# A change to a kernel

A Trainium2 kernel in raw Bass. Each change is traced through the code before it is run; then its result is given, and at the end why.

## The inputs

From the reference program:

~~~python
kernel_name = 'mk_xattn_ffn_d4_seqx_r8_c213b9'
~~~

The reference program's inputs, by name, type and shape:

~~~text
x: float32 [32, 64, 128]
ctx_1024: float32 [32, 64, 128]
_lenS2: int32 [32]
mask_BxS2_bk0: bool [32, 64]
L0_xattn_igate_w: float32 [4, 384]
L0_xattn_igate_b: float32 [4]
L0_xattn_fgate_w: float32 [4, 384]
L0_xattn_fgate_b: float32 [4]
L0_xattn_out_w: float32 [128]
L0_ffn_router_w: float32 [8, 128]
L0_ffn_w1: float32 [8, 256, 128]
L0_ffn_b1: float32 [8, 256]
L0_ffn_w2: float32 [8, 128, 256]
L0_ffn_b2: float32 [8, 128]
L1_xattn_Wq: float32 [128, 1024]
L1_xattn_Wk: float32 [128, 1024]
L1_xattn_Wv: float32 [128, 1024]
L1_xattn_Wo: float32 [1024, 128]
L1_xattn_q_norm_w: float32 [64]
L1_xattn_k_norm_w: float32 [64]
L1_ffn_gate_w: float32 [8, 128]
L1_ffn_up_w: float32 [8, 128, 128]
L1_ffn_up_b: float32 [8, 128]
L1_ffn_down_w: float32 [8, 128, 128]
L1_ffn_down_b: float32 [8, 128]
L1_ffn_sh_up_w: float32 [128, 128]
L1_ffn_sh_up_b: float32 [128]
L1_ffn_sh_down_w: float32 [128, 128]
L1_ffn_sh_down_b: float32 [128]
L2_xattn_sa_wq: float32 [128, 1024]
L2_xattn_sa_wk: float32 [128, 1024]
L2_xattn_sa_wv: float32 [128, 1024]
L2_xattn_sa_wo: float32 [1024, 128]
L2_xattn_sa_bo: float32 [128]
L2_xattn_ca_wq: float32 [128, 1024]
L2_xattn_ca_wk: float32 [128, 1024]
L2_xattn_ca_wv: float32 [128, 1024]
L2_xattn_ca_wo: float32 [1024, 128]
L2_xattn_ca_bo: float32 [128]
L2_xattn_ln1_g: float32 [128]
L2_xattn_ln1_b: float32 [128]
L2_xattn_ln2_g: float32 [128]
L2_xattn_ln2_b: float32 [128]
L2_xattn_ln3_g: float32 [128]
L2_xattn_ln3_b: float32 [128]
L2_xattn_fc1_w: float32 [128, 512]
L2_xattn_fc1_b: float32 [512]
L2_xattn_fc2_w: float32 [512, 128]
L2_xattn_fc2_b: float32 [128]
L2_ffn_ternary_weight: int32 [128, 128]
L2_ffn_bias: float32 [128]
L2_ffn_act_scale: float32 []
L3_xattn_Wq: float32 [128, 128]
L3_xattn_bq: float32 [128]
L3_xattn_Wk: float32 [128, 128]
L3_xattn_bk: float32 [128]
L3_xattn_Wv: float32 [128, 128]
L3_xattn_bv: float32 [128]
L3_xattn_Wo: float32 [128, 128]
L3_xattn_bo: float32 [128]
L3_ffn_W_in: float32 [128, 512]
L3_ffn_b_in: float32 [512]
L3_ffn_W_out: float32 [512, 128]
L3_ffn_b_out: float32 [128]
~~~

## The kernel

This version passes the check below. Parts that the changes do not touch are left out, as marked.

~~~python
from contextlib import ExitStack
import concourse.bass as bass
from concourse import mybir
F32 = mybir.dt.float32
I32 = mybir.dt.int32
U32 = mybir.dt.uint32
U8 = mybir.dt.uint8
ALU = mybir.AluOpType
ACT = mybir.ActivationFunctionType
AX = mybir.AxisListType.X
ABSMAX = bass.bass_isa.ReduceOp.absmax
P = 128
B, S, D = 32, 64, 128
T = B * S
TILES = T // P
PAIRS = TILES // 2
PT = 2 * P
# ... lines 18 to 23 left out
SECTIONS = [
# ... lines 25 to 31 left out
    ("l3_wq", 128), ("l3_wk", 128), ("l3_wv", 128), ("l3_wo", 128), ("l3_qkvb", 3),
    ("l3_in", 512), ("l3_inb", 4), ("l3_out", 512),
]
WIDTH = sum(n for _, n in SECTIONS)
# ... lines 36 to 43 stand in the diff
            e: before.base[e] + before.per[e] * before.reps for e in "av"}) if before else (0, {"a": BUMP, "v": BUMP})
# ... lines 45 to 50 stand in the diff
        return self._emptied(self.reps - 1, j, 0)
    def filled(self, p, name):
        return p * len(self.units) + (self.filled0 + self.names.index(name) + 1)
    def _emptied(self, p, j, back):
        e = self.units[j][1]
        order = sum(1 for _, k in self.units[:j + 1] if k == e)
        return self.sems[e], p * self.per[e] + (self.base[e] + order - back * self.per[e])
    def emptied(self, p, name):
        return self._emptied(p, self.names.index(name), 0)
    def emptied_before(self, p, name):
# ... lines 61 to 66 stand in the diff
        return self._emptied(p, last, 1)
def build_program(nc, wpack, x_in, ctxT_in, rows_in, moeb_in, lens_in, mask_in, tern_in, scale_in, out,
                  layers=8):
    es = ExitStack()
    with es:
# ... lines 72 to 76 left out
        wcol, at = {}, 0
# ... lines 78 to 80 left out
        def w(name):
            a, n = wcol[name]
            return W[:, a:a + n]
        x_all = sb("x_all", [P, TILES, D])
        xT_all = sb("xT_all", [P, T])
        ctxT_all = sb("ctxT_all", [P, T])
# ... lines 87 to 89 left out
        rows = sb("rows", [P, len(ROWS), D])
        moeb = sb("moeb", [9, 2, D])
        ternw = sb("ternw", [P, D])
        ident = sb("ident", [P, P])
# ... lines 94 to 103 left out
        work = sb("work", [P, 12288])
# ... lines 105 to 115 left out
        headmask8 = sb("headmask8", [P, 8])
# ... lines 117 to 122 left out
        ones = sb("ones", [1, P])
        amax = sb("amax", [P, 16])
        eps = sb("eps", [P, 1])
        big = es.enter_context(nc.psum_tensor("banks", [P, 8, 512], F32))
        def bank(i):
            return big[:, i, :]
        ybank = bank(6)[:, 0:PT].rearrange("p (u d) -> p u d", u=2)
# ... lines 130 to 138 left out
        def cols(ap2, p):
            return ap2[:, bass.ds(PT * p, PT)]
# ... lines 141 to 148 left out
        banks_filled = sem("banks_filled")
        act_emptied = sem("act_emptied")
        dve_emptied = sem("dve_emptied")
# ... lines 152 to 154 left out
        xt_stored = sem("xt_stored")
        staged = sem("staged")
        inputs_used = sem("inputs_used")
        var_ready = sem("var_ready")
        rstd_ready = sem("rstd_ready")
        gates_merged = sem("gates_merged")
        out_ready = sem("out_ready")
# ... lines 162 to 169 stand in the diff
        first.units = []
        first.per = {"a": 0, "v": 0}
        scans = [[(f"arg{p}", "a"), (f"qa{p}", "v"), (f"qb{p}", "v")] for p in range(PAIRS)]
        lstm = stage(scans[0] + sum(((scans[p + 1] if p + 1 < PAIRS else []) + [(f"n{p}", "v")] for p in range(PAIRS)),
                                    []), 1, shift=4)
# ... lines 175 to 187 left out
        scores4 = [(f"s{u}{half}", "v") for u in range(2) for half in range(2)]
        values4 = [(f"v{c}", "a") for c in range(4)]
        moe0 = stage([])
        moe0.body = stage(moe_units(False), PAIRS - 1)
# ... lines 192 to 197 left out
        att1.pro = moe0.last
        att1.body = stage(scores4 + queries8 + [("sums", "a")] + turned4 + scaling8[0:4] + mixed4 + scaling8[4:8]
                          + values4, PAIRS - 1)
        att1.epi = stage(scores4 + turned4 + mixed4, 1)
# ... lines 202 to 204 left out
        moe1.pro = stage([("route", "v")], 1)
        moe1.body = stage([("route", "v"), ("combT", "a")] + ups5 + spreads4, PAIRS - 1)
        moe1.epi = stage([("combT", "a")] + ups5 + spreads4, 1)
# ... lines 208 to 215 left out
        def closed(s):
            s.tail = stage(turned4 + [("last_" + n, k) for n, k in mixed4], 1)
# ... lines 218 to 220 left out
        closed(satt)
        carried(catt)
        closed(catt)
# ... lines 224 to 235 stand in the diff
                8: [hid3, out3]}
        run = [s for k in range(layers + 1) for s in plan[k]]
        weight_group = {lstm: 0, moe0: 1, att1: 2, moe1: 3}
        class Handoff:
            def __init__(self, name, n):
                self.sem, self.n = sem(name), n
            def at(self, p, k):
                return self.sem, p * self.n + k
# ... lines 244 to 274 left out
        def take_root(g, s, p, k):
            take_root_of(g, root(s, p, k), main)
# ... lines 277 to 282 left out
        def turn_normed(pe, g, read=None):
            pe.wait_ge(xn_ready, g)
            pe.wait_ge(xt_stored, g)
            for u in range(2):
                ins = pe.transpose(xtbank[:, u * P:(u + 1) * P], xn[:, u, :], ident[:])
                if read and u == 0:
                    ins.then_inc(read, 1)
            ins.then_inc(xt_filled, 1)
        settled = sem("settled")
        def settle(pe):
            pe.sem_inc(settled, 1)
        def store_turned(act, g, p):
            act.wait_ge(xt_filled, g + BUMP)
            act.activation(cols(xT_all, p), xtbank, ACT.Copy).then_inc(xt_stored, 1)
        def g_of(s, p):
            return p + PAIRS * stages_run.index(s)
# ... lines 299 to 301 left out
        def before(eng, p):
            return eng.snap((p + (PAIRS - 1)) & (PAIRS - 1))
# ... lines 304 to 413 left out
        def first_scalar(act):
            act.preload_act_table_set("natural_log_exp_and_others")
            for p in range(PAIRS):
                act.wait_ge(xt_filled, p + 1 + BUMP)
                act.activation(cols(xT_all, p), turn_banks[p % 2], ACT.Copy).then_inc(xt_stored, 1)
# ... lines 419 to 423 left out
        def first_tensor(pe):
            gw = w("gates").rearrange("p (k g d h) -> p k g d h", k=3, g=2, d=2)
            def gates(p):
                pe.wait_ge(xt_stored, p + 2)
# ... lines 428 to 459 left out
        def lstm_tensor(pe):
            s = lstm
            def values(p):
                if p:
                    pe.wait_ge(*v_taken.at(p - 1, 1))
                for u in range(2):
                    c = PT * p + P * u
                    ins = pe.matmul(v_bank[:, u * P:(u + 1) * P], ctxT_all[:, c:c + P], lstm_center, start=True,
                                    stop=True)
                ins.then_inc(v_filled.sem, 1)
# ... lines 470 to 495 left out
            def heads(p):
# ... lines 497 to 530 left out
        def lstm_scalar(act):
            s = lstm
            def values(p):
                act.wait_ge(*v_filled.at(p, 1))
                act.activation(lstm_v[p % 2][:, :, 0:32], v_bank.rearrange("p (g e) -> p g e", e=32), ACT.Copy) \
                    .then_inc(v_taken.sem, 1)
# ... lines 537 to 568 left out
        def lstm_vector(v, opening):
# ... lines 570 to 596 left out
            def scale(p):
# ... lines 598 to 650 left out
        def lstm_pool(g):
# ... lines 652 to 659 left out
            def spread(p):
# ... lines 661 to 885 left out
        def moe_shared(s):
# ... lines 887 to 1006 left out
            def vector_steps(v):
# ... lines 1008 to 1040 left out
                def scale(ring, i, k):
# ... lines 1042 to 1102 left out
        sm = work[:, 6144:8192].rearrange("p (u n) -> p u n", u=2)
        pT = work[:, 8192:10240].rearrange("p (u c t) -> p u c t", u=2, c=8)
        oT = work[:, 10240:12288].rearrange("p (u c t) -> p u c t", u=2, c=8)
        mxs = small[:, 0:32].rearrange("p (u g) -> p u g", u=2)
        rs = small[:, 32:64].rearrange("p (u g) -> p u g", u=2)
        def soft_in(v, s, i, p, u, neg, h):
# ... lines 1109 to 1135 left out
            act.activation(sm[:, u, :], sm[:, u, :], ACT.Exp, scale=scale).then_inc(h["exp"].sem, 1)
# ... lines 1137 to 1145 left out
        def probs_turned(pe, s, i, p, u, ready):
            pe.wait_ge(*ready.at(p, u + 1))
            for half in range(2):
                name = f"p{u}{half}"
                pe.wait_ge(*s.bank_free(i, name))
                for c in range(4):
                    ins = pe.transpose(bank(s.bank(name))[:, c * P:(c + 1) * P],
                                       sm[:, u, 512 * half + c * P:512 * half + (c + 1) * P], ident[:])
                ins.then_inc(banks_filled, 1)
        def store_probs(act, s, i, u, pT=pT):
            for half in range(2):
                act.wait_ge(banks_filled, s.filled(i, f"p{u}{half}"))
                act.activation(pT[:, u, 4 * half:4 * half + 4, :].rearrange("p c t -> p (c t)"),
                               bank(s.bank(f"p{u}{half}")), ACT.Copy).then_inc(act_emptied, 1)
        def attention(tag, s, wq, wk, wv, wo, group, neg, end):
# ... lines 1161 to 1164 left out
            scale = 64.0 ** -0.5
            wq, wk, wv = (w(n).rearrange("p (c f) -> p c f", f=P) for n in (wq, wk, wv))
            wo = w(wo).rearrange("p (c f) -> p c f", f=D)
            vv, pT, oT = (work[:, 2048 * k:2048 * k + 2048] for k in range(3))
            vv = vv.rearrange("p (u n) -> p u n", u=2)
            pT, oT = (t.rearrange("p (u c t) -> p u c t", u=2, c=8) for t in (pT, oT))
# ... lines 1171 to 1193 left out
            def emptied_before(ring, i, name):
                if isinstance(i, int):
                    return s.pro.emptied(0, name)
                return ring.emptied_before(i, name)
# ... lines 1198 to 1256 left out
            def values(pe, ring, i, p):
                pe.wait_ge(staged, g_of(s, p) + 1 - PAIRS)
                for c in range(4):
                    u, n = c // 2, c % 2
                    settle(pe)
                    pe.wait_ge(*ring.bank_free(i, f"v{c}"))
                    pe.matmul(bank(ring.bank(f"v{c}")), cs[:, u * P:(u + 1) * P],
                              wv[:, 4 * n:4 * n + 4, :].rearrange("p c f -> p (c f)"), start=True, stop=True) \
                        .then_inc(banks_filled, 1)
# ... lines 1266 to 1287 left out
            def tensor(pe, follow):
# ... lines 1289 to 1324 left out
                def result(taken):
                    for u in range(2):
                        if taken:
                            settle(pe)
                            pe.wait_ge(*taken[u])
                        for c in range(8):
                            ins = pe.matmul(ybank[:, u, :], oT[:, u, c, :], wo[:, c, :], start=(c == 0),
                                            stop=(c == 7))
                    ins.then_inc(y_filled, 1)
# ... lines 1334 to 1373 left out
            def head_roots_made(act, ring, i):
                act.wait_ge(banks_filled, ring.filled(i, "sums"))
                act.activation(head_roots, bank(ring.bank("sums"))[:, 0:PT], ACT.Ln, bias=eps[:, 0:1],
                               scale=1.0 / 64).then_inc(act_emptied, 1)
# ... lines 1378 to 1463 left out
        def plain_attention(tag, s, wq, wk, wv, wo, source, neg, end):
# ... lines 1465 to 1496 left out
            def tensor_head(pe):
                pe.wait_ge(weights_in[4], 16)
                pe.wait_ge(act_emptied, s.pro.base["a"])
                pe.wait_ge(dve_emptied, s.pro.base["v"])
# ... lines 1501 to 1503 left out
            def tensor(pe, follow):
                def scores(ring, i, u):
                    for half in range(2):
                        settle(pe)
                        pe.wait_ge(*ring.bank_free(i, f"s{u}{half}"))
# ... lines 1509 to 1520 left out
                def values(ring, i, p):
                    pe.wait_ge(staged, g_of(s, p) + 1 - PAIRS)
                    for c in range(4):
                        u, n = c // 2, c % 2
                        settle(pe)
                        pe.wait_ge(*ring.bank_free(i, f"v{c}"))
                        pe.matmul(bank(ring.bank(f"v{c}")), vsrc[:, u * P:(u + 1) * P],
                                  wv[:, 4 * n:4 * n + 4, :].rearrange("p c f -> p (c f)"), start=True, stop=True) \
                            .then_inc(banks_filled, 1)
                    pe.drain().then_inc(inputs_used, 1)
                def mix(ring, i, u, prefix, turned):
                    pe.wait_ge(*turned)
                    for b in range(2):
                        settle(pe)
                        pe.wait_ge(*ring.bank_free(i, f"{prefix}o{u}{b}"))
# ... lines 1536 to 1547 left out
                def result(ring, i, prefix):
                    for u in range(2):
                        settle(pe)
                        pe.wait_ge(*ring.emptied(i, f"{prefix}o{u}1"))
                        for c in range(8):
                            ins = pe.matmul(ybank[:, u, :], oT[:, u, c, :], wo[:, c, :], start=(c == 0),
                                            stop=(c == 7))
                    ins.then_inc(y_filled, 1)
                def part(ring, i, p):
                    if ring is s.body:
                        pe.wait_ge(*ring.emptied_before(i, "qk7"))
# ... lines 1559 to 1571 left out
                    else:
# ... lines 1573 to 1575 left out
                        pe.wait_ge(act_emptied, turns.base["a"])
                        pe.wait_ge(dve_emptied, turns.base["v"])
# ... lines 1578 to 1588 left out
            def scalar(act, follow):
                def heads(ring, i, prefix, u):
                    for b in range(2):
                        act.wait_ge(banks_filled, ring.filled(i, f"{prefix}o{u}{b}"))
                        act.activation(oT[:, u, :, b * S:(b + 1) * S],
                                       bank(ring.bank(f"{prefix}o{u}{b}")).rearrange("p (c q) -> p c q", q=S),
                                       ACT.Copy).then_inc(act_emptied, 1)
                def values(ring, i, c):
                    act.wait_ge(banks_filled, ring.filled(i, f"v{c}"))
                    act.activation(vv[:, c // 2, 512 * (c % 2):512 * (c % 2) + 512], bank(ring.bank(f"v{c}")),
                                   ACT.Copy).then_inc(act_emptied, 1)
# ... lines 1600 to 1623 left out
            def vector(v, follow):
                def softmax_in(ring, i, p):
                    for u in range(2):
                        for half in range(2):
                            v.wait_ge(banks_filled, ring.filled(i, f"s{u}{half}"))
                            v.tensor_tensor(sm[:, u, 512 * half:512 * half + 512].rearrange("p (c k) -> p c k", k=P),
                                            bank(ring.bank(f"s{u}{half}")).rearrange("p (c k) -> p c k", k=P),
                                            cols(neg, p)[:, None, u * P:(u + 1) * P].to_broadcast([P, 4, P]), ALU.add) \
                                .then_inc(dve_emptied, 1)
# ... lines 1633 to 1639 left out
                def part(ring, i, p):
                    v.drain()
                    softmax_in(ring, i, p)
                    soft_out(v, p, 0, h)
                    soft_out(v, p, 1, h)
                    if ring is not s.one:
                        end[0](v, s, p - 1)
                        end[1](v, s, p - 1)
                    elif hid3 in run:
                        (weight_scales if s is satt else quantise_weights)(v)
# ... lines 1650 to 1683 left out
        def end_decoder(gain, shift, bias):
            def first_part(v, s, p, read=None):
                v.wait_ge(y_filled, p + yb(s))
                ins = v.tensor_tensor(xr[:], ybank, pair(tok_all, p), ALU.add)
                if read:
                    ins.then_inc(read, 1)
# ... lines 1690 to 1692 left out
            def second_part(v, s, p):
# ... lines 1694 to 1703 left out
                v.tensor_tensor(pair(tok_all, p), xn[:], row(bias), ALU.add)
            return first_part, second_part
        y_read = Handoff("y_read", 1)
        tern_ready = Handoff("tern_ready", 1)
        tern_filled = Handoff("tern_filled", 1)
# ... lines 1709 to 1715 stand in the diff
            return roots[ffn2][0] + (2 if isinstance(p, int) and p == 0 else 3 * p + 1)
        def tern_root(p):
            return roots[ffn2][0] + (24 if isinstance(p, int) and p == PAIRS - 1 else 3 * p + 5)
        def outer_turn(p):
# ... lines 1720 to 1725 stand in the diff
            up_product(pe, ffn2, p, w("fc1"), cols(xT_all, p))
        def ffn_tensor_head(pe):
            pe.wait_ge(act_emptied, ffn2.base["a"])
            ffn_up(pe, 0)
        def ffn_tensor(pe):
            s = ffn2
            def down(p):
                settle(pe)
                pe.wait_ge(*s.emptied(p, "up1"))
                settle(pe)
                pe.wait_ge(*y_read.at(p, 1))
                down_product(pe, w("fc2"), ffn_hT)
            def ternary(p):
# ... lines 1739 to 1745 stand in the diff
            down(0)
            turn_normed(pe, g_of(s, 0))
            ffn_up(pe, 1)
            down(1)
            turn_normed(pe, outer_turn(0))
# ... lines 1751 to 1753 left out
            turn_normed(pe, outer_turn(1))
            with pe.Fori(2, PAIRS - 1) as p:
                ffn_up(pe, p + 1)
                turn_normed(pe, tern_turn(p - 2))
# ... lines 1758 to 1767 stand in the diff
            wv = weights.rearrange("p (c f) -> p c f", f=P)
            for j in range(2):
                pe.wait_ge(*s.bank_free(p, f"up{j}"))
# ... lines 1771 to 1784 left out
        def ffn_scalar(act):
            s = ffn2
            def hidden(p):
                for j in range(2):
                    act.wait_ge(banks_filled, s.filled(p, f"up{j}"))
# ... lines 1790 to 1792 left out
                    ins.then_inc(act_emptied, 1)
            def store_rounded(p):
                act.wait_ge(xt_filled, outer_turn(p) + BUMP)
                act.activation(tz, xtbank, ACT.Identity, bias=actscale[:, 2:3], scale=actscale[:, 1:2]) \
                    .then_inc(xt_stored, 1)
            hidden(0)
            store_turned(act, g_of(s, 0), PAIRS - 1)
            hidden(1)
            store_rounded(0)
            hidden(2)
            store_rounded(1)
            with act.Fori(2, PAIRS - 1) as p:
# ... lines 1805 to 1813 stand in the diff
            def product_added(p):
                v.wait_ge(y_filled, p + yb(s))
                v.tensor_tensor(xd, ybank, pair(tok_all, p), ALU.add).then_inc(y_read.sem, 1)
# ... lines 1817 to 1830 left out
            def clipped(p):
                v.wait_ge(xt_stored, outer_turn(p) + 1)
# ... lines 1833 to 1835 left out
            def ternary_added(p):
                v.drain()
                v.wait_ge(*tern_filled.at(p, 1))
# ... lines 1839 to 1862 left out
                ternary_added(p - 1)
                outer(p)
            last_norm(PAIRS - 2)
# ... lines 1866 to 1872 stand in the diff
            take_root_of(g, outer_root(0), main)
            with g.Fori(1, PAIRS) as p:
# ... lines 1875 to 1883 stand in the diff
        vx5 = work[:, 512:1088].rearrange("p (u b c n) -> p u b c n", u=2, b=2, c=8)
        rs3 = small[:, 32:64].rearrange("p (g a) -> p g a", a=2)
        o3 = work[:, 1536:1792].rearrange("p (u d) -> p u d", u=2)
        o3T = work[:, 1792:2048]
        kx = work[:, 2048:4096].rearrange("p (c h k) -> p c h k", c=4, h=8)
        h3 = {k: Handoff(f"l3_{k}", 2) for k in ("arg", "exp")}
# ... lines 1890 to 2036 stand in the diff
                g.tensor_tensor(kx[:, 2 * u:2 * u + 2, :, :],
                                k3[:, u * P:(u + 1) * P].rearrange("p (b k) -> p b k", b=2)[:, :, None, :]
                                .to_broadcast([P, 2, 8, S]),
                                headmask8[:, None, :, None].to_broadcast([P, 2, 8, S]), ALU.mult) \
                    .then_inc(h3["spread"].sem, 1)
        def att3_vector(v):
            s = att3
            def divided(ring, i, name):
                v.wait_ge(banks_filled, ring.filled(i, name))
                heads = bank(ring.bank(name))[:, 0:288].rearrange("p (g n) -> p g n", n=18)
                v.reciprocal(rs3, heads[:, :, 16:18])
                v.drain()
# ... lines 2049 to 2076 stand in the diff
        q_ready = Handoff("q_ready", 1) if layers == 8 else None
        hq_ready = Handoff("hq_ready", 1) if layers == 8 else None
        amax_asked = sem("amax_asked")
        amax_given = sem("amax_given")
# ... lines 2081 to 2085 left out
        def hid3_tensor(pe):
# ... lines 2087 to 2089 left out
            for d in range(PAIRS // 2):
                pe.wait_ge(q_ready.sem, d + 1)
                for c in range(4):
                    pe.wait_ge(*s.bank_free(d, f"up{c}"))
                    pe.matmul(bank(s.bank(f"up{c}")), wv[:, c, :], xT_all[:, 2 * PT * d:2 * PT * d + 2 * PT],
                              start=True, stop=True).then_inc(banks_filled, 1)
        def hid3_scalar(act):
# ... lines 2097 to 2099 left out
            for d in range(PAIRS // 2):
                for c in range(4):
                    act.wait_ge(banks_filled, s.filled(d, f"up{c}"))
                    act.activation(hid[:, c, 2 * PT * d:2 * PT * d + 2 * PT], bank(s.bank(f"up{c}")), ACT.Gelu,
                                   bias=w("l3_inb")[:, c:c + 1]).then_inc(act_emptied, 1)
# ... lines 2105 to 2139 left out
        def hid3_vector(v):
            s = hid3
            early = T - PT
            v.wait_ge(xt_stored, LAST)
            v.tensor_reduce(amax[:, 4:5], xT_all[:, 0:early], AX, ALU.max, apply_absolute_value=True)
            v.wait_ge(xt_stored, LAST + 1)
# ... lines 2146 to 2155 left out
            def maxima(d):
                for c in range(4):
                    v.wait_ge(*s.emptied(d, f"up{c}"))
# ... lines 2159 to 2177 left out
        def out3_scalar(act):
            act.wait_ge(hq_scale_known, 1)
            for p in range(1, PAIRS):
                units = hid[:, :, PT * p:PT * p + PT]
                act.activation(units, units, ACT.Copy, scale=amax[:, 2:3]).then_inc(hq_scaled.sem, 1)
# ... lines 2183 to 2193 left out
        def out3_vector(v):
# ... lines 2195 to 2200 left out
            def rounding(p):
                v.wait_ge(*hq_scaled.at(p - 1, 1))
# ... lines 2203 to 2234 left out
        if att3 in run:
# ... lines 2236 to 2239 left out
        def stage_inputs(g, s, p):
            k = g_of(s, p)
            g.wait_ge(xt_stored, k + 2 - PAIRS)
            g.wait_ge(inputs_used, k + 1 - PAIRS)
            if s not in (att1, att3, catt):
                g.tensor_copy(xs[:], cols(xT_all, p))
            if s in (att1, catt, att3):
                g.tensor_copy(cs[:], cols(ctxT_all, p))
            g.drain().then_inc(staged, 1)
# ... lines 2249 to 2267 left out
        def _(sp):
# ... lines 2269 to 2273 left out
            for i in range(5):
                a = wcol[bounds[i]][0]
                z = wcol[bounds[i + 1]][0] if bounds[i + 1] else WIDTH
                if i == 1:
                    sp.dma_start(ctxT_all[:], ctxT_in).then_inc(ctx_in_done, 16)
                    sp.dma_start(rows[:], rows_in.partition_broadcast(P)).then_inc(rest_in, 16)
# ... lines 2280 to 2296 left out
        def _(g):
# ... lines 2298 to 2331 left out
            g.drain().then_inc(inputs_used, 1)
            g.wait_ge(ctx_in_done, 16)
            pending = (first, None)
            for s in run + [None]:
                if s in (hid3, out3):
                    if s is hid3:
                        take_last(g, pending)
                        hid3_pool(g)
                        pending = None
# ... lines 2341 to 2347 left out
                if s is lstm:
                    lstm_pool(g)
                    pending = (s, None)
                    continue
                if s is moe0:
# ... lines 2353 to 2360 left out
                    take_root(g, s, PAIRS - 2, 1)
                    pending = (s, None)
                    continue
                if s is ffn2:
                    take_last(g, pending)
                    ffn_pool(g)
                    pending = (hid3, None)
# ... lines 2368 to 2373 stand in the diff
                    prog[s][3](g, 0)
                    take_last(g, (pending[0], None))
                    with g.Fori(1, PAIRS - 1) as p:
                        stage_inputs(g, s, p + 1)
                        prog[s][3](g, p)
                        take_root(g, s, p - 1, 1)
                    take_root(g, s, PAIRS - 2, 1)
                    pending = (s, None)
                    continue
                if s is moe1:
# ... lines 2384 to 2389 left out
                    with g.Fori(2, PAIRS - 1) as p:
                        stage_inputs(g, s, p + 1)
                        prog[s][3](g, p + 1)
                        take_root(g, s, p - 2, 1)
                    take_root(g, s, PAIRS - 3, 1)
                    take_root(g, s, PAIRS - 2, 1)
# ... lines 2396 to 2414 stand in the diff
                        columns_max(g)
                    with g.Fori(1, PAIRS - 1) as p:
                        stage_inputs(g, s, p + 1)
                        take_root(g, s, p - 1, 1)
                    take_root(g, s, PAIRS - 2, 1)
                    pending = (s, None)
# ... lines 2421 to 2428 left out
                pending = (s, early)
        @block.vector
        def _(v):
# ... lines 2432 to 2446 left out
            v.drain().then_inc(dve_emptied, BUMP)
# ... lines 2448 to 2452 left out
        def _(act):
            act.drain().then_inc(xt_stored, 1)
            act.drain().then_inc(act_emptied, BUMP)
# ... lines 2456 to 2460 left out
        def _(pe):
            first_tensor(pe)
            for s in run:
                if s not in (moe0, att1):
                    pe.wait_ge(act_emptied, s.base["a"])
                    pe.wait_ge(dve_emptied, s.base["v"])
                if s is not tern:
                    program(pe, s, 0)
def pack(i):
# ... lines 2470 to 2498 left out
    rows = {"out_w": "L0_xattn_out_w", "sa_bo": "L2_xattn_sa_bo", "ca_bo": "L2_xattn_ca_bo", "fc2_b": "L2_xattn_fc2_b",
# ... lines 2500 to 2526 left out
~~~

## The check

Each version is built for the chip and then run in the instruction-level simulator with its race detector on. The run must end, and the outputs must be finite and agree with the reference within bounds. A version can fail by a data race, a semaphore race, a deadlock, NaN or inf, wrong values, a read of memory that it has not written, or a refusal by the build. The simulator fills memory that was never written with NaN and refuses most reads of bytes that still belong to an earlier tile.

## Change 1, to the kernel above

~~~diff
--- before.py
+++ after.py
@@ -36,8 +36,8 @@
 ROWS = ["out_w", "sa_bo", "ca_bo", "ln1_g", "ln1_b", "ln2_g", "ln2_b", "ln3_g", "ln3_b", "fc2_b",
         "tern_b", "l3_bo", "l3_bout"]
 class Stage:
-    def __init__(self, index, units, before, sems, reps=PAIRS, ring=6, shift=0):
-        self.index, self.units, self.reps, self.shift = index, units, reps, shift
+    def __init__(self, index, units, before, sems, reps=PAIRS, ring=6, shift=0, banks=None):
+        self.index, self.units, self.reps, self.shift, self.banks = index, units, reps, shift, banks
         self.names = [n for n, _ in units]
         self.sems = sems
         self.filled0, self.base = (before.filled0 + len(before.units) * before.reps, {
@@ -45,6 +45,8 @@
         self.per = {e: sum(1 for _, k in units if k == e) for e in "av"}
         self.ring = ring
     def bank(self, name):
+        if self.banks:
+            return self.banks[name]
         return (self.names.index(name) + self.shift) % self.ring
     def last_in(self, bank):
         j = max(k for k in range(len(self.units)) if (k + self.shift) % self.ring == bank)
@@ -61,6 +63,10 @@
         return self._emptied(p, self.names.index(name), 1)
     def bank_free(self, p, name):
         j = self.names.index(name)
+        if self.banks:
+            same = [k for k, n in enumerate(self.names) if self.banks[n] == self.banks[name]]
+            at = same.index(j)
+            return self._emptied(p, same[at - 1], 0 if at else 1)
         if j >= self.ring:
             return self._emptied(p, j - self.ring, 0)
         last = max(k for k in range(len(self.units)) if k % self.ring == j % self.ring)
@@ -162,8 +168,8 @@
         out_stored = sem("out_stored")
         sems = {"a": act_emptied, "v": dve_emptied}
         stages = []
-        def stage(units, reps=PAIRS, shift=0):
-            s = Stage(len(stages), units, stages[-1] if stages else None, sems, reps, shift=shift)
+        def stage(units, reps=PAIRS, shift=0, banks=None):
+            s = Stage(len(stages), units, stages[-1] if stages else None, sems, reps, shift=shift, banks=banks)
             stages.append(s)
             return s
         first = stage([("none", "a")])
@@ -224,12 +230,14 @@
         ffn2 = stage([("up0", "a"), ("up1", "a")])
         tern = stage([])
         att3 = stage([])
-        att3.pro = stage([("qk", "a")], 1)
-        att3.one = stage(scores4 + [("qk", "a"), ("p00", "a"), ("p01", "a"), ("v", "v"), ("p10", "a"), ("p11", "a")], 1)
-        att3.body = stage(scores4 + [("o", "v"), ("qk", "a"), ("p00", "a"), ("p01", "a"), ("oT", "a"), ("v", "v"),
-                                   ("p10", "a"), ("p11", "a")], PAIRS - 2)
-        att3.epi = stage(scores4 + [("o", "v"), ("p00", "a"), ("p01", "a"), ("oT", "a"), ("v", "v"), ("p10", "a"),
-                                    ("p11", "a"), ("o_last", "v"), ("oT_last", "a")], 1)
+        banks3 = {"s00": 2, "s01": 3, "s10": 0, "s11": 1, "o": 4, "qk": 5, "p00": 2, "p01": 3, "v": 4, "p10": 0,
+                  "p11": 1, "o_last": 4}
+        queries1, first2, second2 = [("qk", "a")], [("s00", "v"), ("s01", "v")], [("s10", "v"), ("s11", "v")]
+        turned3 = [("p00", "a"), ("p01", "a"), ("v", "v"), ("p10", "a"), ("p11", "a")]
+        att3.pro = stage(queries1 + first2, 1, banks=banks3)
+        att3.one = stage(second2 + queries1 + turned3 + first2, 1, banks=banks3)
+        att3.body = stage([("o", "v")] + second2 + queries1 + turned3 + first2, PAIRS - 2, banks=banks3)
+        att3.epi = stage([("o", "v")] + second2 + turned3 + [("o_last", "v")], 1, banks=banks3)
         hid3 = stage([(f"up{c}", "a") for c in range(4)], PAIRS // 2)
         out3 = stage([])
         plan = {0: [], 1: [lstm], 2: [moe0], 3: [att1], 4: [moe1], 5: [satt, catt, ffn2], 6: [tern], 7: [att3],
@@ -1709,7 +1717,7 @@
         xd = work[:, 8192:8192 + 2 * D].rearrange("p (u d) -> p u d", u=2)
         ffn_hT = work[:, 10240:10240 + 4 * PT].rearrange("p (c t) -> p c t", t=PT)
         tz = work[:, 4096:4096 + PT]
-        tbank = bank(5)[:, 0:PT].rearrange("p (u d) -> p u d", u=2)
+        tbank = bank(4)[:, 0:PT].rearrange("p (u d) -> p u d", u=2)
         def inner_root(p):
             return roots[ffn2][0] + (1 if isinstance(p, int) and p == 0 else 3 * p)
         def outer_root(p):
@@ -1720,6 +1728,8 @@
             return g_of(ffn2, 0) + (1 if isinstance(p, int) and p == 0 else 2 * p)
         def tern_turn(p):
             return g_of(ffn2, 0) + (2 * p + 3 if not isinstance(p, int) or p < PAIRS - 2 else p + 9)
+        def bias_row(pe, y, name):
+            pe.matmul(y, ones[:], rows[0:1, ROWS.index(name), :], start=True, stop=False)
         def ffn_up(pe, p):
             settle(pe)
             pe.wait_ge(xt_stored, g_of(ffn2, p) + 2 - PAIRS)
@@ -1739,7 +1749,7 @@
                 settle(pe)
                 pe.wait_ge(*tern_ready.at(p, 1))
                 for u in range(2):
-                    pe.matmul(tbank[:, u, :], ones[:], rows[0:1, ROWS.index("tern_b"), :], start=True, stop=False)
+                    bias_row(pe, tbank[:, u, :], "tern_b")
                     ins = pe.matmul(tbank[:, u, :], tz[:, u * P:(u + 1) * P], ternw[:], start=False, stop=True)
                 ins.then_inc(tern_filled.sem, 1)
             pe.wait_ge(converted, 1)
@@ -1758,10 +1768,11 @@
                 ternary(p - 1)
                 down(p + 1)
                 turn_normed(pe, outer_turn(p))
+            att3_queries(pe, att3.pro, 0, 0)
             turn_normed(pe, tern_turn(PAIRS - 3))
-            att3_tensor_head(pe)
             ternary(PAIRS - 2)
             turn_normed(pe, outer_turn(PAIRS - 1))
+            att3_scores(pe, att3.pro, 0, 0, 0)
             turn_normed(pe, tern_turn(PAIRS - 2))
             ternary(PAIRS - 1)
         def up_product(pe, s, p, weights, src):
@@ -1805,9 +1816,15 @@
                 hidden(p + 1)
                 store_turned(act, tern_turn(p - 2), p - 2)
                 store_rounded(p)
+            att3_queries_taken(act, att3.pro, 0)
+            act.drain()
+            for k in range(8):
+                ins = act.activation(kx[:, :, k, :], k3.rearrange("p (c k) -> p c k", c=4), ACT.Copy,
+                                     scale=headmask8[:, k:k + 1])
+            ins.then_inc(h3["spread"].sem, 2)
             store_turned(act, tern_turn(PAIRS - 3), PAIRS - 3)
-            att3_scalar_head(act)
             store_rounded(PAIRS - 1)
+            act.preload_act_table(ACT.Exp)
             store_turned(act, tern_turn(PAIRS - 2), PAIRS - 2)
         def ffn_vector(v):
             s = ffn2
@@ -1866,7 +1883,9 @@
             v.tensor_copy(vx[:, :, 16:18], parity[:, None, :].to_broadcast([P, 32, 2]))
             v.drain().then_inc(inputs_used, 2 * PAIRS)
             clipped(PAIRS - 1)
+            soft_in(v, att3.pro, 0, 0, 0, None, h3)
             ternary_added(PAIRS - 1)
+            soft_in(v, att3.one, 0, 0, 1, None, h3)
             last_norm(PAIRS - 1)
         def ffn_pool(g):
             take_root_of(g, inner_root(0), inner)
@@ -1875,9 +1894,9 @@
                 take_root_of(g, inner_root(p), inner)
                 take_root_of(g, outer_root(p), main)
                 take_root_of(g, tern_root(p - 1), third)
-            att3_pool(g, att3.pro, 0)
+            g.drain().then_inc(staged, 2 * PAIRS)
+            stage_inputs(g, att3, 0)
             take_root_of(g, tern_root(PAIRS - 1), third)
-            g.drain().then_inc(staged, 2 * PAIRS)
         q3 = work[:, 0:256]
         k3 = work[:, 256:512]
         vx = work[:, 512:1088].rearrange("p (g n) -> p g n", n=18)
@@ -1890,147 +1909,165 @@
         h3["values"] = Handoff("l3_values", 1)
         h3["spread"] = Handoff("l3_spread", 2)
         end3 = end_residual("l3_bout")
-        def steps3(eng, part):
+        turned_filled = Handoff("l3_turned_filled", 1)
+        turned_taken = Handoff("l3_turned_taken", 1)
+        obank = bank(6)[:, PT:2 * PT]
+        def att3_free(ring, i, name):
             s = att3
-            for ring in (s.one, s.body, s.epi):
-                if eng is nc.tensor:
-                    eng.wait_ge(act_emptied, ring.base["a"])
-                    eng.wait_ge(dve_emptied, ring.base["v"])
-                if ring is s.one:
-                    part(ring, 0, 0, 1)
-                elif ring is s.body:
-                    part(ring, 0, 1, None)
-                    with eng.Fori(2, PAIRS - 1) as p:
-                        part(ring, p - 1, p, 2)
-                else:
-                    part(ring, 0, PAIRS - 1, 2)
+            if ring is s.one and name == "qk":
+                return s.pro.emptied(0, "qk")
+            if ring is s.one and name == "v":
+                return ring.emptied(0, "s10")
+            if ring is s.epi and name in ("o", "p00", "p01"):
+                return s.body.emptied(PAIRS - 3, {"o": "v", "p00": "s00", "p01": "s01"}[name])
+            return ring.bank_free(i, name)
         def att3_queries(pe, ring, i, p):
-            pe.wait_ge(xt_stored, g_of(att3, p) + 3 - PAIRS)
+            pe.wait_ge(xt_stored, g_of(att3, p) + 2 - PAIRS)
             settle(pe)
-            pe.wait_ge(*ring.bank_free(i, "qk"))
+            pe.wait_ge(*att3_free(ring, i, "qk"))
             bk = bank(ring.bank("qk"))
-            pe.matmul(bk[:, 0:PT], w("l3_wq"), cols(xT_all, p + 1), start=True, stop=True)
-            pe.matmul(bk[:, PT:2 * PT], w("l3_wk"), cols(ctxT_all, p + 1), start=True, stop=True) \
+            pe.matmul(bk[:, 0:PT], w("l3_wq"), cols(xT_all, p), start=True, stop=True)
+            pe.matmul(bk[:, PT:2 * PT], w("l3_wk"), cols(ctxT_all, p), start=True, stop=True) \
                 .then_inc(banks_filled, 1)
-        def att3_tensor_head(pe):
-            pe.wait_ge(act_emptied, att3.pro.base["a"])
-            att3_queries(pe, att3.pro, 0, -1)
+        def att3_scores(pe, ring, i, p, u):
+            pe.wait_ge(*h3["spread"].at(p, u + 1))
+            for half in range(2):
+                settle(pe)
+                pe.wait_ge(*att3_free(ring, i, f"s{u}{half}"))
+            settle(pe)
+            for b in range(2):
+                c = 2 * u + b
+                for g in range(2):
+                    ins = pe.matmul(bank(ring.bank(f"s{u}{g}"))[b * S:(b + 1) * S, :],
+                                    q3[g * S:(g + 1) * S, c * S:(c + 1) * S],
+                                    kx[g * S:(g + 1) * S, c, :, :].rearrange("p h k -> p (h k)"),
+                                    start=True, stop=True)
+                    if b:
+                        ins.then_inc(banks_filled, 1)
+        def att3_probs_turned(pe, ring, i, p, u, read=None):
+            pe.wait_ge(*h3["exp"].at(p, u + 1))
+            for half in range(2):
+                name = f"p{u}{half}"
+                settle(pe)
+                pe.wait_ge(*att3_free(ring, i, name))
+                for c in range(4):
+                    ins = pe.transpose(bank(ring.bank(name))[:, c * P:(c + 1) * P],
+                                       sm[:, u, 512 * half + c * P:512 * half + (c + 1) * P], ident[:])
+                    if read and not half and not c:
+                        ins.then_inc(read, 1)
+                ins.then_inc(banks_filled, 1)
         def att3_tensor(pe):
             s = att3
             def heads(ring, i, p, name):
+                settle(pe)
                 pe.wait_ge(*h3["values"].at(p, 1))
                 settle(pe)
-                pe.wait_ge(*ring.bank_free(i, name))
+                pe.wait_ge(*att3_free(ring, i, name))
                 settle(pe)
                 for u in range(2):
-                    for b in range(2):
-                        for hp in range(8):
+                    for hp in range(8):
+                        for b in range(2):
                             a = (8 * u + hp) * 18
                             ins = pe.matmul(bank(ring.bank(name))[b * S:(b + 1) * S, a:a + 18],
                                             pT[:, u, hp, b * S:(b + 1) * S], vx5[:, u, b, hp, :],
                                             start=True, stop=True)
                 ins.then_inc(banks_filled, 1)
-            def heads_turned(ring, i, name, source):
+            def heads_turned(ring, i, source):
+                settle(pe)
                 pe.wait_ge(*ring.emptied(i, source))
+                for u in range(2):
+                    ins = pe.transpose(obank[:, u * P:(u + 1) * P], o3[:, u, :], ident[:])
+                ins.then_inc(turned_filled.sem, 1)
+            def result(p):
                 settle(pe)
-                pe.wait_ge(*ring.bank_free(i, name))
+                pe.wait_ge(*turned_taken.at(p, 1))
                 for u in range(2):
-                    ins = pe.transpose(bank(ring.bank(name))[:, u * P:(u + 1) * P], o3[:, u, :], ident[:])
-                ins.then_inc(banks_filled, 1)
-            def result(ring, i, name):
-                pe.wait_ge(*ring.emptied(i, name))
-                for u in range(2):
-                    pe.matmul(ybank[:, u, :], ones[:], rows[0:1, ROWS.index("l3_bo"), :], start=True, stop=False)
+                    bias_row(pe, ybank[:, u, :], "l3_bo")
                     ins = pe.matmul(ybank[:, u, :], o3T[:, u * P:(u + 1) * P], w("l3_wo"), start=False, stop=True)
                 ins.then_inc(y_filled, 1)
-            def part(ring, i, p, turn):
-                for u in range(2):
-                    pe.wait_ge(*h3["spread"].at(p, u + 1))
-                    for half in range(2):
-                        pe.wait_ge(*ring.bank_free(i, f"s{u}{half}"))
-                        settle(pe)
-                    for b in range(2):
-                        c = 2 * u + b
-                        for g in range(2):
-                            ins = pe.matmul(bank(ring.bank(f"s{u}{g}"))[b * S:(b + 1) * S, :],
-                                            q3[g * S:(g + 1) * S, c * S:(c + 1) * S],
-                                            kx[g * S:(g + 1) * S, c, :, :].rearrange("p h k -> p (h k)"),
-                                            start=True, stop=True)
-                            if b:
-                                ins.then_inc(banks_filled, 1)
-                if ring is not s.one:
-                    if ring is s.body:
-                        pe.wait_ge(*ring.emptied_before(i, "p11"))
-                        settle(pe)
-                    heads(ring, i, p - 1, "o")
-                if turn == 1:
-                    turn_normed(pe, g_of(s, p))
-                if ring is not s.epi:
-                    att3_queries(pe, ring, i, p)
-                probs_turned(pe, ring, i, p, 0, h3["exp"])
-                if turn == 2:
-                    turn_normed(pe, g_of(s, p) - 1)
-                if ring is not s.one:
-                    heads_turned(ring, i, "oT", "o")
+            def values(ring, i, p):
+                settle(pe)
                 pe.wait_ge(staged, g_of(s, p) + 1 - PAIRS)
                 settle(pe)
-                pe.wait_ge(*ring.bank_free(i, "v"))
+                pe.wait_ge(*att3_free(ring, i, "v"))
                 settle(pe)
                 for c in range(4):
                     for half in range(2):
                         ins = pe.matmul(bank(ring.bank("v"))[half * S:(half + 1) * S, c * D:(c + 1) * D],
                                         cs[:, c * S:(c + 1) * S], w("l3_wv"), start=True, stop=True)
                 ins.then_inc(banks_filled, 1)
-                pe.drain().then_inc(inputs_used, 1)
+            def part(ring, i, p, turn):
+                if ring is s.body:
+                    pe.wait_ge(*ring.emptied_before(i, "p11"))
+                elif ring is s.epi:
+                    pe.wait_ge(*s.body.emptied(PAIRS - 3, "p11"))
                 if ring is not s.one:
-                    result(ring, i, "oT")
-                probs_turned(pe, ring, i, p, 1, h3["exp"])
-                if ring is s.epi:
+                    heads(ring, i, p - 1, "o")
+                att3_scores(pe, ring, i, p, 1)
+                if ring is not s.one:
+                    heads_turned(ring, i, "o")
+                if ring is not s.epi:
+                    settle(pe)
+                    att3_queries(pe, ring, i, p + 1)
+                settle(pe)
+                att3_probs_turned(pe, ring, i, p, 0)
+                if ring is not s.one:
+                    result(p - 1)
+                if turn:
+                    settle(pe)
+                    turn_normed(pe, g_of(s, p) - 1)
+                settle(pe)
+                values(ring, i, p)
+                if ring is s.one:
+                    turn_normed(pe, g_of(s, p))
+                settle(pe)
+                att3_probs_turned(pe, ring, i, p, 1, inputs_used)
+                if ring is not s.epi:
+                    settle(pe)
+                    att3_scores(pe, ring, i, p + 1, 0)
+                else:
                     turn_normed(pe, g_of(s, p))
                     pe.wait_ge(*ring.emptied(i, "p11"))
-                    settle(pe)
                     heads(ring, i, p, "o_last")
-                    heads_turned(ring, i, "oT_last", "o_last")
-                    result(ring, i, "oT_last")
-            steps3(pe, part)
+                    heads_turned(ring, i, "o_last")
+                    result(p)
+            part(s.one, 0, 0, False)
+            part(s.body, 0, 1, False)
+            with pe.Fori(2, PAIRS - 1) as p:
+                part(s.body, p - 1, p, True)
+            part(s.epi, 0, PAIRS - 1, True)
         def att3_queries_taken(act, ring, i):
             act.wait_ge(banks_filled, ring.filled(i, "qk"))
             bk = bank(ring.bank("qk"))
             act.activation(q3, bk[:, 0:PT], ACT.Identity, bias=w("l3_qkvb")[:, 0:1])
             act.activation(k3, bk[:, PT:2 * PT], ACT.Identity, bias=w("l3_qkvb")[:, 1:2]) \
                 .then_inc(act_emptied, 1)
-        def att3_scalar_head(act):
-            att3_queries_taken(act, att3.pro, 0)
         def att3_scalar(act):
             s = att3
-            def heads_turned(ring, i, name):
-                act.wait_ge(banks_filled, ring.filled(i, name))
-                act.activation(o3T, bank(ring.bank(name))[:, 0:PT], ACT.Identity, bias=w("l3_qkvb")[:, 2:3]) \
-                    .then_inc(act_emptied, 1)
+            def heads_taken(p):
+                act.wait_ge(*turned_filled.at(p, 1))
+                act.activation(o3T, obank, ACT.Identity, bias=w("l3_qkvb")[:, 2:3]).then_inc(turned_taken.sem, 1)
             def part(ring, i, p, turn):
-                if turn == 1:
-                    store_turned(act, g_of(s, p), before(act, p))
                 soft_exp(act, p, 0, 8.0 ** -0.5, h3)
+                if ring is not s.one:
+                    heads_taken(p - 1)
                 if ring is not s.epi:
                     att3_queries_taken(act, ring, i)
+                store_probs(act, ring, i, 0)
                 soft_exp(act, p, 1, 8.0 ** -0.5, h3)
-                for half in range(2):
-                    act.wait_ge(banks_filled, ring.filled(i, f"p0{half}"))
-                    act.activation(pT[:, 0, 4 * half:4 * half + 4, :].rearrange("p c t -> p (c t)"),
-                                   bank(ring.bank(f"p0{half}")), ACT.Copy).then_inc(act_emptied, 1)
-                if turn == 2:
+                if turn:
                     store_turned(act, g_of(s, p) - 1, p - 2)
-                if ring is not s.one:
-                    heads_turned(ring, i, "oT")
-                for half in range(2):
-                    act.wait_ge(banks_filled, ring.filled(i, f"p1{half}"))
-                    act.activation(pT[:, 1, 4 * half:4 * half + 4, :].rearrange("p c t -> p (c t)"),
-                                   bank(ring.bank(f"p1{half}")), ACT.Copy).then_inc(act_emptied, 1)
+                if ring is s.one:
+                    store_turned(act, g_of(s, p), PAIRS - 1)
+                store_probs(act, ring, i, 1)
                 if ring is s.epi:
                     store_turned(act, g_of(s, p), p - 1)
-                    heads_turned(ring, i, "oT_last")
-            act.preload_act_table(ACT.Exp)
-            steps3(act, part)
+                    heads_taken(p)
+            part(s.one, 0, 0, False)
+            part(s.body, 0, 1, False)
+            with act.Fori(2, PAIRS - 1) as p:
+                part(s.body, p - 1, p, True)
+            part(s.epi, 0, PAIRS - 1, True)
         def att3_pool(g, ring, i):
             g.wait_ge(*ring.emptied(i, "qk"))
             for u in range(2):
@@ -2049,28 +2086,31 @@
                 v.tensor_tensor(o3.rearrange("p u (c a e) -> p (u c) a e", a=2, e=8),
                                 heads[:, :, 0:16].rearrange("p g (a e) -> p g a e", a=2),
                                 rs3[:, :, :, None].to_broadcast([P, 16, 2, 8]), ALU.mult).then_inc(dve_emptied, 1)
-            def part(ring, i, p, turn):
-                v.drain()
-                soft_in(v, ring, i, p, 0, None, h3)
-                if turn == 2:
-                    end3[1](v, s, p - 2)
-                soft_in(v, ring, i, p, 1, None, h3)
-                if ring is not s.one:
-                    divided(ring, i, "o")
+            def values(ring, i):
                 v.wait_ge(banks_filled, ring.filled(i, "v"))
                 v.tensor_tensor(vx[:, :, 0:16].rearrange("p g (a e) -> p g a e", a=2),
                                 bank(ring.bank("v")).rearrange("p (g a e) -> p g a e", a=2, e=8),
                                 parity[:, None, :, None].to_broadcast([P, 32, 2, 8]), ALU.mult) \
                     .then_inc(dve_emptied, 1)
                 v.drain().then_inc(h3["values"].sem, 1)
-                if ring is not s.one:
-                    end3[0](v, s, p - 1)
-                if ring is s.epi:
-                    end3[1](v, s, p - 1)
-                    divided(ring, i, "o_last")
-                    end3[0](v, s, p)
-                    end3[1](v, s, p)
-            steps3(v, part)
+            def part(ahead, j, ring, i, p, turn):
+                v.drain()
+                soft_in(v, ahead, j, p, 0, None, h3)
+                divided(ring, i, "o")
+                if turn:
+                    end3[1](v, s, p - 2)
+                soft_in(v, ring, i, p, 1, None, h3)
+                end3[0](v, s, p - 1)
+                values(ring, i)
+            values(s.one, 0)
+            part(s.one, 0, s.body, 0, 1, False)
+            with v.Fori(2, PAIRS - 1) as p:
+                part(s.body, p - 2, s.body, p - 1, p, True)
+            part(s.body, PAIRS - 3, s.epi, 0, PAIRS - 1, True)
+            end3[1](v, s, PAIRS - 2)
+            divided(s.epi, 0, "o_last")
+            end3[0](v, s, PAIRS - 1)
+            end3[1](v, s, PAIRS - 1)
         hid = work[:, 0:4 * T].rearrange("p (c t) -> p c t", c=4)
         hqs = [work[:, 4 * T + 1024 * k:4 * T + 1024 * k + 4 * PT].rearrange("p (c t) -> p c t", c=4) for k in range(2)]
         wsc = w("m0_up")[:, 0:1536]
@@ -2368,6 +2408,19 @@
                     continue
                 if s is tern:
                     continue
+                if s is att3:
+                    att3_pool(g, s.one, 0)
+                    stage_inputs(g, s, 1)
+                    att3_pool(g, s.body, 0)
+                    take_root(g, s, 0, 1)
+                    stage_inputs(g, s, 2)
+                    with g.Fori(2, PAIRS - 1) as p:
+                        att3_pool(g, s.body, p - 1)
+                        take_root(g, s, p - 1, 1)
+                        stage_inputs(g, s, p + 1)
+                    take_root(g, s, PAIRS - 2, 1)
+                    pending = (s, None)
+                    continue
                 stage_inputs(g, s, 0)
                 if s is att1:
                     stage_inputs(g, s, 1)
@@ -2396,19 +2449,6 @@
                     pending = (s, None)
                     continue
                 take_last(g, (pending[0], None))
-                if s is att3:
-                    att3_pool(g, s.one, 0)
-                    stage_inputs(g, s, 1)
-                    att3_pool(g, s.body, 0)
-                    stage_inputs(g, s, 2)
-                    take_root(g, s, 0, 1)
-                    with g.Fori(2, PAIRS - 1) as p:
-                        att3_pool(g, s.body, p - 1)
-                        stage_inputs(g, s, p + 1)
-                        take_root(g, s, p - 1, 1)
-                    take_root(g, s, PAIRS - 2, 1)
-                    pending = (s, None)
-                    continue
                 if s in (satt, catt):
                     stage_inputs(g, s, 1)
                     if s is satt and hid3 in run:
~~~

### Trace

1. Hunks in order.
 - `Stage` gains an explicit `banks` map, used by `bank` and `bank_free`.
 - att3's units are regrouped. pro is qk,s00,s01. one is s10,s11,qk,p00,p01,v,p10,p11,s00,s01. body puts o in front of that list, six reps. epi is o,s10,s11,p00,p01,v,p10,p11,o_last.
 - `tbank` moves from bank 5 to bank 4; `bias_row` is factored out.
 - ffn PE runs pair 0's queries and first scores early.
 - ffn ACT takes q3/k3 and builds kx itself (spread += 2), and the Exp preload moves.
 - ffn DVE runs both pair-0 `soft_in` calls.
 - ffn Pool stages pair 0 before the last tern root.
 - att3 PE/ACT/DVE are reordered; the turned heads go to `obank` (bank 6, columns 256:512) with two new semaphores.
 - Pool gets an att3 branch without `take_last`.

2. Fill order. PE in a body part issues `heads` (o), scores u=1 (s10,s11), queries (qk), p00,p01, v, p10,p11, then scores u=0 (s00,s01). That equals the body list. In one the o is absent, and epi ends with o_last. pro gets qk first, then s00,s01 in the ffn tail. The last `ffn_up` (pair 7) was issued in the loop, so ffn2's fills precede. `banks_filled` targets agree.

3. Release order. ACT: qk,p00,p01,p10,p11 per part, without qk in epi; the heads no longer count in `act_emptied`. DVE: pro s00,s01 and one s10,s11 in `ffn_vector`, then `values(s.one, 0)`, then `part(s.one, 0, s.body, 0, 1, ...)` releases one's s00,s01, body's o, s10,s11, v. With p=2 the ahead pair is body 0. The Fori ends at p=6 with ahead=body 4, ring=body 5; epi uses ahead=body 5. All match.

4. `bank_free` numbers.
 - one: v count 5, a count 5. p00 is first in bank 2, so it waits on s00 one rep back: base_v+4-5 = base_v-1, which is pro's s00. p01 gives base_v. s10 gives base_a-1, already all of ffn2. qk and v are overridden.
 - body: v count 6. o waits on v, base_v+4-6 = base_v-2, which is one's third of five v releases. p00 gives base_v-1, one's s00. qk gives base_a+1-5, one's qk. s10 gives base_a-1, one's p10.
 - epi: a count 4. s10 gives base_a+3-4, the last body p10. o, p00 and p01 would be off, and `att3_free` replaces them with `s.body.emptied(PAIRS - 3, ...)`, rep 5, the last. o_last waits on epi's v. Each wait names the right predecessor.

5. Can one's v overwrite bank 4 while DVE still reads tern 7 there? `att3_free` gives `ring.emptied(0, "s10")`. DVE runs `ternary_added(PAIRS - 1)` before `soft_in(v, att3.one, ...)`, and that queue is strict FIFO, so s10's release follows the tbank read. Queries use bank 5, pro scores banks 2 and 3, ffn up banks 0 and 1: no overlap.

6. Bank 6 now holds both ybank and obank, and the Trainium skill makes two engines in one bank and quadrant a collision even at disjoint columns. PE turns heads p-1 into obank after DVE released o; that `divided` follows `end3[0](p-2)`, the previous ybank reader. ACT reads obank, increments `turned_taken`, and only then does `result(p-1)` write ybank. DVE's next ybank read waits on `y_filled`, while ACT's next obank read waits on a turn gated by the next `divided`. In epi, `end3[0](6)` precedes `divided(o_last)`. No pair is loose. `bias_row` with start=True clears the bank's bits, but obank holds finished transposes and u=0 is complete before u=1 starts.

7. kx on ACT. `att3_queries_taken` writes k3, `act.drain()` follows, then eight Copy activations with output [P,4,64], input [P,4,64] and scale [P,1]. Index c equals 2u+b as in the Pool form. The increment of 2 sits on the last one, on a FIFO engine, so spread.at(0,1) and at(0,2) both pass. Pool's next kx write waits on one's qk emptied; PE filled that qk after scores u=1 of pair 0. The same chain protects q3, k3 and the spread count: one gives 4, body i gives 6+2i, and body 5 gives 16 for pair 7.

8. Turn counters. Let G be g_of(ffn2,0), with PAIRS=8. Queries 0 wait `xt_stored` G+10; turns through G+12 were issued already. Queries 7 in body p=6 wait G+17, supplied by turn G+16 in one. Turns in parts 2..7 are G+17..G+22 and epi adds G+23; ACT stores them with the same numbers.

9. Staging. Before ffn `staged` is G-8; +16 gives G+8, and staging pair 0 gives G+9, which PE's values await. `inputs_used` is G-7+16 = G+9 from the DVE drain before `clipped(PAIRS - 1)`, which is what pair 0 needs. Later increments ride on p10's first transpose; PE matmuls complete in program order, so cs is read by then.

10. Does a cycle arise at the join? Pool stages pair 0, needing that DVE drain, then serves tern root 7. DVE needs s00 (PE after turn G+14), tern 7, s10, then the root. PE's part one issues s10 with spread already 2, then waits exp u=0 from ACT, which ends ffn at turn G+15, issued earlier. PE reaches turn G+16 after values, whose waits are met. ACT runs `soft_exp` u=1 before that store; DVE's s10 work gives its argument. Progress holds.

11. Steady loop: Pool takes root p-1 after spreading. DVE's `end3[0](p-1)` needs only result p-1, which follows ACT's heads. Pool then stages p+1 once p10's first transpose of pair p is done. DVE's next `end3[1]` uses the root taken. No engine waits on its own later work.

12. SBUF reuse. sm u=0 of p+1 is written after s00(p+1) filled, behind PE's transposes of sm. vx of p is written after v filled, behind heads p-1. pT, o3 and o3T follow the same PE order. xn is rewritten by `end3[1](p-1)` in part p+1 only after a fill behind the turn.

13. The early `soft_in` lets ACT write pT[0] (columns 8192:9216) while DVE finishes ffn pair 7, and `xd` is 8192:8704. Could `last_norm(PAIRS - 1)` read xd? `product_added(7)` fills it for the inner norm, ahead of the outer norm, which precedes turn G+14; the bodies of `ternary_added` and `last_norm` are left out. The printed lines show no later reader. Scratch under sm and `small` in ffn is likewise not shown.

14. Removed `take_last` before att3: ffn's 24 roots, inner, outer and tern, are all taken in `ffn_pool`, ending at offset 24. Its body is left out, but no untaken root is visible.

15. Weighing: bank waits, counters and the joins close. The riskiest new access is obank beside ybank, closed by `pe.wait_ge(*turned_taken.at(p, 1))` and by DVE's order of `end3[0]` before the next `divided`. Remaining doubt is unseen ffn scratch overlapping early pair-0 work. The forecast is a pass.

Verdict before the run: it passes the check (chance of passing: 73 in 100).

### Result

The version passed the check. It also gave the right result on a Trainium2 chip.

## Why change 1 passed

A near version failed with a data race:

~~~text
RaceCondition: Single-core race (core 0)
READ(work) without proper synchronization with prior op WRITE(work) which is Activation instruction #930, but this READ is only synchronized with Activation instructions through #927.
Prior Instruction I-4043 : ACT Activation out=[dt.float32@work_set+256:[[12288, 128], [1, 256]]] in=[dt.float32@banks_set+2816:[[4096, 128], [1, 256]], dt.float32@weights_set+20322:[[21352, 128], [1, 1]], 1, 0] func=ActivationFunctionType.Identity  update:S[act_emptied]++1
[cut]
~~~

From that version to this one:

~~~diff
--- before.py
+++ after.py
@@ -1818,4 +1818,5 @@
                 store_rounded(p)
             att3_queries_taken(act, att3.pro, 0)
+            act.drain()
             for k in range(8):
                 ins = act.activation(kx[:, :, k, :], k3.rearrange("p (c k) -> p c k", c=4), ACT.Copy,
~~~

The easiest place to break is the kx build that ScalarE now does itself. `att3_queries_taken(act, att3.pro, 0)` writes `k3` (`work[:, 256:512]`) and the next ScalarE instructions are eight `ACT.Copy` activations that read it. Strict FIFO issue does not make the first write visible to those reads. `act.drain()` between them does: a skill page says drain waits for the engine to go fully idle.

The near version lacks only that line. Its message names the prior write as an Identity activation with output `work_set+256`, 256 wide, updating `act_emptied`, which is exactly the `k3` write. The read is not printed, but is likely a Copy of the `k3.rearrange(...)` loop: it is synchronized only through Activation #927, and the write is #930.

The rule, that a same-engine read after write needs completion and not program order, comes from the message. The VectorE page agrees, with a trn2 measurement that includes a ScalarE accumulator output read stale as the next `scale`. The near version was not run on a chip.

In the other places Pool builds kx, and it first waits on `ring.emptied(i, "qk")`, the completion count of that same write. Beyond this, `obank` shares bank 6 with `ybank`; `turned_taken` and the DVE order keep the engines apart.

The trace in hindsight. The forecast was right. Step 7 decided it: it named the `k3` write, the drain and the Copy activations, though it did not say that without the drain FIFO order would be too weak, and step 15 ranked `obank` as the riskiest access instead. One number is false: step 13 gives `xd` as columns 8192:8704, but `work[:, 8192:8192 + 2 * D]` with D = 128 is 8192:8448. It still lies inside the columns of pT[0], so the doubt raised there is unchanged. Recounted: base_v-2 for body's o, spread 16 for pair 7, G+10 and G+17 for the turns, G+9 for staging; all agree. Steps 13 and 14 rested partly on left-out ffn scratch and Pool lines. The passing run settles those doubts for the checker's race and value tests. On the chip, the result shown is a correct output.

To carry over. When work moves from another engine onto the one that produced its input, the old cross-engine wait goes with it; check that a drain or a completion wait stands between the producer and the first read on that engine.
